# A change to a kernel

A Trainium2 kernel in raw Bass. Each change is traced through the code before it is run; then its result is given, and at the end why.

## The inputs

From the reference program:

~~~python
kernel_name = 'mk_decoder_postln_d1_seqx_r4_c392f3'
~~~

The reference program's inputs, by name, type and shape:

~~~text
x: float32 [2, 512, 1024]
ctx_4096: float32 [2, 1024, 1024]
L0_attn_Wq: float32 [1024, 1024]
L0_attn_Wk: float32 [1024, 1024]
L0_attn_Wv: float32 [1024, 1024]
L0_attn_Wo: float32 [1024, 1024]
L0_xattn_x1_scale: float32 [1]
L0_xattn_x1_zp: float32 [1]
L0_xattn_x2_scale: float32 [1]
L0_xattn_x2_zp: float32 [1]
L0_ffn_g_codes: int32 [2752, 1024]
L0_ffn_g_absmax: float32 [2752, 16]
L0_ffn_g_lora_a: float32 [1024, 16]
L0_ffn_g_lora_b: float32 [16, 2752]
L0_ffn_u_codes: int32 [2752, 1024]
L0_ffn_u_absmax: float32 [2752, 16]
L0_ffn_u_lora_a: float32 [1024, 16]
L0_ffn_u_lora_b: float32 [16, 2752]
L0_ffn_d_codes: int32 [1024, 2752]
L0_ffn_d_absmax: float32 [1024, 43]
L0_ffn_d_lora_a: float32 [2752, 16]
L0_ffn_d_lora_b: float32 [16, 1024]
~~~

## The kernel

This version passes the check below. Parts that the changes do not touch are left out, as marked.

~~~python
from contextlib import ExitStack
import numpy as np
import concourse.bass as bass
from concourse import mybir
ALU = mybir.AluOpType
ACT = mybir.ActivationFunctionType
AX_X = mybir.AxisListType.X
F32 = mybir.dt.float32
# ... lines 9 to 14 stand in the diff
TOK = B * S
TT = TOK // P
ST = S // P
KT = D // P
HEADS = 16
HD = D // HEADS
PAIRS = HEADS // 2
DFF = 2752
FT = -(-DFF // P)
FP = FT // 2
QB = 64
R = 16
NSRC = 1024
SLOTS = 4
EPS = 1e-5
MASKED = -1e30
ROUND = 1.5 * 2.0 ** 23
QMID = 128.0
NF4 = [-1.0, -0.6961928009986877, -0.5250730514526367, -0.39491748809814453, -0.28444138169288635,
# ... lines 34 to 40 stand in the diff
    hi = ctx.enter_context(nc.sbuf_tensor(f"{name}_hi", [P, SLOTS, BANK], F32R))
    lo = ctx.enter_context(nc.sbuf_tensor(f"{name}_lo", [P, SLOTS, BANK], F32R))
    return raw, hi, lo
def three_products(nc, out, a_hi, a_lo, b_hi, b_lo, start, stop):
    nc.tensor.matmul(out, a_hi, b_hi, start=start, stop=False)
    nc.tensor.matmul(out, a_hi, b_lo, start=False, stop=False)
    return nc.tensor.matmul(out, a_lo, b_hi, start=False, stop=stop)
def qkv_phase(nc, act_hi, act_lo, qkv, xT, w_qkv):
    NPASS = 3 * D // BANK
    with ExitStack() as ctx:
        x_raw = ctx.enter_context(nc.sbuf_tensor("x_raw", [P, 2, TOK], F32))
        w_raw, w_hi, w_lo = weight_split_slots(ctx, nc, "w_qkv")
        acc = ctx.enter_context(nc.psum_tensor("qkv_acc", [P, TT, BANK], F32))
        sem = lambda n: ctx.enter_context(nc.semaphore(n))
# ... lines 55 to 58 left out
        w_hi_done = sem("w_hi_done")
        w_lo_done = sem("w_lo_done")
# ... lines 61 to 66 left out
        def _(sp):
            for kt in range(KT):
                if kt >= 2:
                    sp.wait_ge(x_lo_done, kt - 1)
                sp.dma_start(x_raw[:, kt % 2, :], xT[kt]).then_inc(x_landed[kt % 2], 16)
        @block.gpsimd
        def _(pool):
            with pool.Fori(0, NPASS) as n:
                for kt in range(KT):
                    pool.wait_ge(w_lo_done, n * KT + (kt + 1))
                    pool.dma_start(w_raw[:, kt % SLOTS, :], w_qkv[bass.ds(n * KT + kt, 1)].rearrange("a p n -> p (a n)")
                                   ).then_inc(w_landed[kt % SLOTS], 16)
        def split_hi(act, n, kt):
            act.wait_ge(w_landed[kt % SLOTS], n * 32 + 16 * (kt // SLOTS + 1))
            act.wait_ge(w_used, n * KT + (kt + 1))
            nc.scalar.activation(w_hi[:, kt % SLOTS, :], w_raw[:, kt % SLOTS, :], ACT.Copy).then_inc(w_hi_done, 1)
        def split_lo(dve, n, kt):
            dve.wait_ge(w_hi_done, n * KT + (kt + 1))
            nc.vector.tensor_tensor(w_lo[:, kt % SLOTS, :], w_raw[:, kt % SLOTS, :],
                                    w_hi[:, kt % SLOTS, :].bitcast(F32), ALU.subtract).then_inc(w_lo_done, 1)
        @block.scalar
        def _(act):
            for kt in range(KT):
                act.wait_ge(x_landed[kt % 2], 16 * (kt // 2 + 1))
                nc.scalar.activation(act_hi[:, kt, :], x_raw[:, kt % 2, :], ACT.Copy).then_inc(x_hi_done, 1)
                if kt < SLOTS:
                    split_hi(act, 0, kt)
            def turn(n, last):
                for kt in range(SLOTS, KT):
                    split_hi(act, n, kt)
                if not last:
                    for kt in range(SLOTS):
                        split_hi(act, n + 1, kt)
                for t in range(0, TT, 2):
                    act.wait_ge(acc_done, n * TT + (t + 1))
                    nc.scalar.activation(qkv[:, t, bass.ds(n * BANK, BANK)], acc[:, t, :], ACT.Copy
                                         ).then_inc(even_out, 1)
# ... lines 104 to 107 left out
        def _(dve):
            dve.sem_inc(w_lo_done, SLOTS)
            for kt in range(KT):
                dve.wait_ge(x_hi_done, kt + 1)
                nc.vector.tensor_tensor(act_lo[:, kt, :], x_raw[:, kt % 2, :], act_hi[:, kt, :].bitcast(F32),
                                        ALU.subtract).then_inc(x_lo_done, 1)
                if kt < SLOTS:
                    split_lo(dve, 0, kt)
            def turn(n, last):
                for kt in range(SLOTS, KT):
                    split_lo(dve, n, kt)
                if not last:
                    for kt in range(SLOTS):
                        split_lo(dve, n + 1, kt)
                for t in range(1, TT, 2):
                    dve.wait_ge(acc_done, n * TT + (t + 1))
                    nc.vector.tensor_copy(qkv[:, t, bass.ds(n * BANK, BANK)], acc[:, t, :]).then_inc(odd_out, 1)
# ... lines 125 to 128 left out
        def _(pe):
            pe.sem_inc(w_used, SLOTS)
            pe.sem_inc(even_out, TT // 2)
            pe.sem_inc(odd_out, TT // 2)
            with pe.Fori(0, NPASS) as n:
                for kt in range(KT):
                    pe.wait_ge(x_lo_done, kt + 1)
                    pe.wait_ge(w_lo_done, n * KT + (kt + 1 + SLOTS))
# ... lines 137 to 144 left out
                    if kt == KT - 1:
                        last.then_inc(acc_done, 1)
                        pe.wait_ge(acc_done, n * TT + TT)
                        pe.sem_inc(w_used, 1)
                    else:
                        last.then_inc(w_used, 1)
def attention_phase(nc, act_hi, act_lo, qkv, ident, ident_r, mask_r, rope):
    UB = 2 + 8 * (PAIRS - 1) + 6
    CR = 2
    with ExitStack() as ctx:
        sb = lambda n, s, d=F32: ctx.enter_context(nc.sbuf_tensor(n, s, d))
        ps = lambda n, s: ctx.enter_context(nc.psum_tensor(n, s, F32))
        sem = lambda n: ctx.enter_context(nc.semaphore(n))
# ... lines 158 to 193 left out
        scale = float(HD) ** -0.5
        LAST = PAIRS - 1
# ... lines 196 to 199 left out
        def tile_units(b, hp, i):
            first = b * UB + 2 + hp * 8
# ... lines 202 to 220 left out
        def _(sp):
# ... lines 222 to 226 left out
        def _(pool):
# ... lines 228 to 230 left out
            def rotate(b, hp):
                for m in range(2):
                    it2 = (b * PAIRS + hp) * 2 + m
                    src = raw(m, b, hp)
# ... lines 235 to 249 left out
        def _(pe):
# ... lines 251 to 272 left out
            def turn_probs(b, hp, i):
                pe.wait_ge(diag_done, step(b, hp, i) + 1 + CR)
                first, units = tile_units(b, hp, i)
# ... lines 276 to 283 left out
            def values(b, hp, i):
                first, units = tile_units(b, hp, i)
# ... lines 286 to 289 left out
                for j in range(i + 1):
                    flat = lambda pt: pt[:, i % 2, j].rearrange("p h q -> p (h q)")
# ... lines 292 to 320 left out
        def _(act):
# ... lines 322 to 327 left out
            def exps(b, hp, i):
# ... lines 329 to 334 left out
                for h in range(2):
                    last = nc.scalar.activation(prob[:, i % 2, h, 0:n], score[:, i % 2, h, 0:n], ACT.Exp,
                                                bias=neg_max[:, i % 2, h:h + 1], scale=scale,
# ... lines 338 to 385 left out
        def _(dve):
# ... lines 387 to 417 left out
            def out_lo(b, hp):
                dve.wait_ge(out_hi_done, b * PAIRS + hp + 1 + CR)
                for h in range(2):
                    r = slice(h * HD, (h + 1) * HD)
                    part = lambda a: a[r, bass.ds(hp, 1), bass.ds(b * S, S)].rearrange("p a (t q) -> p a t q", t=ST)
                    last = nc.vector.tensor_tensor(part(act_lo), out_ps[r, :, h:h + 1].rearrange("p t a q -> p a t q"),
# ... lines 424 to 459 left out
        self.eng, self.sem, self.count = eng, sem, 0
# ... lines 461 to 464 left out
def row_stats(nc, dve, x, stats, mv):
    done = dve.chain
# ... lines 467 to 471 left out
        last = nc.vector.bn_aggr(mv[:, t], stats[:, t])
    done(last)
def inverse_root(nc, dve, mv, rstd, var_ready, root_done):
    done = dve.chain
# ... lines 476 to 485 left out
        self.eng, self.chain = eng, Chain(eng, sem)
def norm_tensors(ctx, nc, name):
    sb = lambda n, s: ctx.enter_context(nc.sbuf_tensor(f"{name}_{n}", s, F32))
    sem = lambda n: ctx.enter_context(nc.semaphore(f"{name}_{n}"))
    return (sb("stats", [P, TT, 2, 6]), sb("mv", [P, TT, 2]), sb("rstd", [P, 4, TT]),
            sem("chain"), sem("var_ready"), sem("root_done"))
# ... lines 492 to 496 left out
def output_phase(nc, act_hi, act_lo, x1, ctx_q, x, w_o, ctx_dram, scales, qc):
    NPASS = D // BANK
    NC = B * KT
    with ExitStack() as ctx:
# ... lines 501 to 503 left out
        stats, mv, rstd, chain, var_ready, root_done = norm_tensors(ctx, nc, "ln1")
        sem = lambda n: ctx.enter_context(nc.semaphore(n))
# ... lines 506 to 512 left out
        w_hi_done = sem("o_w_hi_done")
        w_lo_done = sem("o_w_lo_done")
# ... lines 515 to 520 left out
        def _(sp):
# ... lines 522 to 527 left out
        def _(pool):
# ... lines 529 to 548 left out
        def _(act):
# ... lines 550 to 556 left out
        def _(dve):
# ... lines 558 to 562 left out
            def split(u):
                dve.wait_ge(w_hi_done, u + 1)
                nc.vector.tensor_tensor(w_lo[:, u % SLOTS, :], w_raw[:, u % SLOTS, :],
                                        w_hi[:, u % SLOTS, :].bitcast(F32), ALU.subtract).then_inc(w_lo_done, 1)
# ... lines 567 to 584 left out
        def _(pe):
            for n in range(NPASS):
                for kt in range(KT):
                    u = n * KT + kt
                    pe.wait_ge(w_lo_done, u + 1)
# ... lines 590 to 597 left out
                    if kt == KT - 1:
                        pe.wait_ge(acc_done, (n + 1) * TT)
                        pe.sem_inc(w_used, 1)
                    else:
                        last.then_inc(w_used, 1)
def cross_phase(nc, x1, ctx_q, qc, ident, ident_b):
    with ExitStack() as ctx:
        sb = lambda n, s, d=F32: ctx.enter_context(nc.sbuf_tensor(n, s, d))
        sem = lambda n: ctx.enter_context(nc.semaphore(n))
# ... lines 607 to 614 left out
        stats, mv, rstd, chain, var_ready, root_done = norm_tensors(ctx, nc, "ln2")
# ... lines 616 to 639 left out
        def _(pool):
            nc.gpsimd.memset(ones[:], 1.0).then_inc(ones_set, 1)
        @block.tensor
        def _(pe):
# ... lines 644 to 662 left out
        def _(act):
            for t in range(TT):
                act.wait_ge(q_turned, t + 1)
                nc.scalar.activation(q1T[:, :, t * P:(t + 1) * P], turned[:, t % 2], ACT.Copy).then_inc(q_copied, 1)
            root_on_scalar(nc, act, rstd, var_ready, root_done)
        @block.vector
        def _(dve):
            v = Vec(dve, chain)
            for b in range(B):
                dve.wait_ge(col_done, b + 1)
                nc.vector.tensor_scalar(col_term[:, b], acc[:, b], qc[:, 6:7], None, ALU.mult).then_inc(col_out, 1)
# ... lines 674 to 686 left out
            def finish(t):
# ... lines 688 to 693 left out
                v.chain(nc.vector.scalar_tensor_tensor(out=x1[:, t], in0=y, scalar=qc[:, 8:9], in1=x1[:, t],
                                                       op0=ALU.mult, op1=ALU.add))
# ... lines 696 to 702 left out
            finish(TT - 1)
            row_stats(nc, v, x1, stats, mv)
            inverse_root(nc, v, mv, rstd, var_ready, root_done)
# ... lines 706 to 725 stand in the diff
        hi_done = sem("x_hi_copied")
        lo_done = sem("x_lo_copied")
        t_done = sem("t_done")
        t_low_done = sem("t_low_done")
        t_sum_done = sem("t_sum_done")
        t_hi_done = sem("t_hi_done")
        block = ctx.enter_context(nc.Block())
# ... lines 733 to 739 stand in the diff
                if t >= 2:
                    pe.wait_ge(lo_done, t - 1)
                for kt in range(KT):
                    last = nc.tensor.transpose(turned[:, t % 2, kt], x2[:, t, kt * P:(kt + 1) * P], ident[:])
                last.then_inc(turned_done, 1)
            pe.wait_ge(lo_done, TT)
            pe.wait_ge(a_lo_done, 1)
            for n in range(2):
                c = slice(n * BANK, (n + 1) * BANK)
                for kt in range(KT):
                    both = dict(out=t_ps[:, c], lhsT=a_split[:, kt], rhs=act_hi[:, kt, c])
                    if kt == 0:
                        nc.tensor.matmul(**both, start=True, stop=False)
                    nc.tensor.matmul(t_ps[0:R2, c], a_split[:, kt, 0:R2], act_lo[:, kt, c], start=False,
                                     stop=False, skip_group_check=True)
                    if kt:
                        last = nc.tensor.matmul(**both, start=False, stop=kt == KT - 1)
            last.then_inc(t_done, 1)
        @block.scalar
# ... lines 759 to 766 stand in the diff
            act.wait_ge(t_done, 1)
            nc.scalar.activation(t_low[:], t_ps[R2:2 * R2, :], ACT.Copy).then_inc(t_low_done, 1)
            act.wait_ge(t_sum_done, 1)
            for g in range(2):
# ... lines 771 to 780 stand in the diff
                nc.vector.tensor_tensor(act_lo[:, :, c], turned[:, t % 2], act_hi[:, :, c].bitcast(F32), ALU.subtract
                                        ).then_inc(lo_done, 1)
            dve.wait_ge(t_low_done, 1)
# ... lines 784 to 814 stand in the diff
        code_landed = [sem(f"code_landed{i}") for i in range(2)]
        scale_landed = [sem(f"scale_landed{i}") for i in range(2)]
# ... lines 817 to 824 stand in the diff
        w_ready = sem("w_ready")
        w_hi_done = sem("f_w_hi_done")
        w_lo_done = sem("f_w_lo_done")
        zero_set = sem("zero_set")
        ad_ready = sem("ad_ready")
        pool_passed = sem("pool_passed")
        g_done = sem("g_done")
# ... lines 832 to 888 stand in the diff
                    pool.sem_inc(pool_passed, 1)
                    nc.gpsimd.tensor_copy(b_split[:, e], b_raw[:, e]).then_inc(b_hi_done, 1)
                    pool.wait_ge(b_hi_done, p * 2 + (e + 1))
                    low = slice(2 * R, 4 * R)
                    nc.gpsimd.tensor_tensor(b_split[low, e], b_raw[low, e], b_split[low, e].bitcast(F32),
# ... lines 894 to 1081 stand in the diff
        y_added = sem("l_y_added")
        out_ready = sem("out_ready")
        stored = sem("stored")
        block = ctx.enter_context(nc.Block())
        @block.sync
        def _(sp):
            sp.dma_start(b_raw[:], lora_b).then_inc(b_landed, 16)
            for t in range(TT):
                sp.wait_ge(out_ready, t + 1)
                sp.dma_start(out[t * P:(t + 1) * P, :], y[:, t]).then_inc(stored, 16)
# ... lines 1092 to 1104 stand in the diff
                    pe.wait_ge(y_added, t - 1)
                for n in range(2):
                    c = slice(n * BANK, (n + 1) * BANK)
                    last = nc.tensor.matmul(y_ps[:, t % 2, c], td[:, t * P:(t + 1) * P], b_split[:, c],
                                            start=True, stop=True)
                last.then_inc(y_done, 1)
        @block.vector
        def _(dve):
# ... lines 1113 to 1119 stand in the diff
            for t in range(TT):
                dve.wait_ge(y_done, t + 1)
                nc.vector.tensor_tensor(y[:, t], y[:, t], y_ps[:, t % 2], ALU.add).then_inc(y_added, 1)
            dve.wait_ge(y_added, TT)
# ... lines 1124 to 1127 left out
def constants_phase(nc, ident, ident_b, ident_r, mask_r):
    with nc.semaphore("const_step") as step, nc.sbuf_tensor("mask", [P, P], F32) as mask, nc.Block() as block:
        @block.gpsimd
        def _(pool):
            nc.gpsimd.memset(ident[:], 0.0).then_inc(step, 1)
# ... lines 1133 to 1142 left out
def program(nc, xT, x, w_qkv, w_o, ctx_dram, rope, s1, z1, s2, z2, codes, scales, gu_lora_a, gu_lora_b, d_lora_a,
            d_lora_b, out):
    with ExitStack() as ctx:
        sb = lambda n, s, d=F32: ctx.enter_context(nc.sbuf_tensor(n, s, d))
        act_hi = sb("act_hi", [P, KT, TOK], F32R)
        act_lo = sb("act_lo", [P, KT, TOK], F32R)
        ident = sb("ident", [P, P])
        ident_b = sb("ident_b", [P, P], BF16)
        with nc.sbuf_tensor("ident_r", [P, P], F32R) as ident_r, nc.sbuf_tensor("mask_r", [P, P], F32R) as mask_r:
            constants_phase(nc, ident, ident_b, ident_r, mask_r)
            with nc.sbuf_tensor("qkv", [P, TT, 3 * D], F32) as qkv:
                qkv_phase(nc, act_hi, act_lo, qkv, xT, w_qkv)
                attention_phase(nc, act_hi, act_lo, qkv, ident, ident_r, mask_r, rope)
        x1 = sb("x1", [P, TT, D])
        with nc.sbuf_tensor("ctx_q", [P, B * KT, NSRC], BF16) as ctx_q, nc.sbuf_tensor("qc", [P, 16], F32) as qc:
# ... lines 1158 to 1168 stand in the diff
    cs = np.stack([np.cos(ang), np.sin(ang)]).astype(np.float32)
    cs = np.repeat(cs, 2, axis=2)
    return cs.reshape(2, ST, P, HD).transpose(2, 0, 1, 3)
def kernel(**inputs):
    import concourse.bacc as _bacc
    from concourse.bass_utils import run_bass_kernel_spmd as _run
    g = {k: np.asarray(v) for k, v in inputs.items()}
    f = {k[7:]: v for k, v in g.items() if k.startswith("L0_ffn_")}
    pad = FT * P - DFF
    x = g["x"].reshape(TOK, D)
# ... lines 1179 to 1189 left out
    codes = pairs([up_codes(f["g_codes"]), up_codes(f["u_codes"]),
# ... lines 1191 to 1193 left out
    scales = np.stack([pairs([gs[b], us[b], d_scales[b]]) for b in range(2)])
# ... lines 1195 to 1198 left out
    arrays = {
        "in_xT": x.T.reshape(KT, P, TOK),
        "in_x": x,
        "in_w_qkv": np.concatenate([tiles(g["L0_attn_W" + c]) for c in "qkv"]),
        "in_w_o": tiles(g["L0_attn_Wo"]),
        "in_ctx": g["ctx_4096"].reshape(B * KT, P, NSRC),
        "in_rope": rope_table(),
        "in_s1": g["L0_xattn_x1_scale"], "in_z1": g["L0_xattn_x1_zp"],
        "in_s2": g["L0_xattn_x2_scale"], "in_z2": g["L0_xattn_x2_zp"],
        "in_codes": codes,
# ... lines 1209 to 1215 stand in the diff
    nc = _bacc.Bacc("TRN2", target_bir_lowering=False, num_devices=1)
    args = [nc.dram_tensor(k, v.shape, mybir.dt.from_np(v.dtype), kind="ExternalInput").ap() for k, v in arrays.items()]
    out = nc.dram_tensor("out", (TOK, D), F32, kind="ExternalOutput").ap()
    program(nc, *args, out)
    r = _run(nc, [arrays], core_ids=[0])
    return r.results[0]["out"].reshape(B, S, D)
~~~

## The check

Each version is built for the chip and then run in the instruction-level simulator with its race detector on. The run must end, and the outputs must be finite and agree with the reference within bounds. A version can fail by a data race, a semaphore race, a deadlock, NaN or inf, wrong values, a read of memory that it has not written, or a refusal by the build. The simulator fills memory that was never written with NaN and refuses most reads of bytes that still belong to an earlier tile. The race detector takes semaphore waits and drains, with what follows from them, as order. Queue order serves between TensorE's matmuls and transposes, except in the row-tile case below; on another engine it does not order a compute instruction's write after an earlier compute instruction's read, whatever the distance. It also counts as data races, when nothing orders them, two engines on one PSUM bank and 32-partition quadrant, reads included; two matmuls from different row tiles of one tiling mode into one bank and quadrant; and two Pool instructions in which different Q7 cores both read or both write the same 16 partitions, the cores being counted from each operand's start partition. A wait on an engine's compute instruction covers its earlier compute instructions. Most reads of SBUF or PSUM bytes last written under another tensor's name are refused, padding included.

## Change 1, to the kernel above

~~~diff
--- before.py
+++ after.py
@@ -9,6 +9,7 @@
 F32R = mybir.dt.float32r
 BF16 = mybir.dt.bfloat16
 I32 = mybir.dt.int32
+I16 = mybir.dt.int16
 P = 128
 BANK = 512
 B, S, D = 2, 512, 1024
@@ -34,7 +35,7 @@
        -0.18477343022823334, -0.09105003625154495, 0.0, 0.07958029955625534, 0.16093020141124725,
        0.2461123019456863, 0.33791524171829224, 0.44070982933044434, 0.5626170039176941,
        0.7229568362236023, 1.0]
-LADDER = [(k, -NF4[k] * 4.0 ** k) if k < 7 else (k, NF4[k] * 2.0 ** (5 - 2 * (k - 8))) for k in range(2, 16, 2)]
+LADDER = [(k, -NF4[k] * 4.0 ** k) if k < 7 else (k, NF4[k] * 2.0 ** (5 - 2 * (k - 8))) for k in (1, 3, 5, 8, 10, 12, 14)]
 NL = len(LADDER)
 def weight_split_slots(ctx, nc, name):
     raw = ctx.enter_context(nc.sbuf_tensor(f"{name}_raw", [P, SLOTS, BANK], F32))
@@ -706,20 +707,18 @@
             for t in range(TT):
                 last = normalize(nc, x1[:, t], x1[:, t], mv, rstd, t)
             v.chain(last)
-def turn_phase(nc, act_hi, act_lo, x2, ident, lora_t, ad, lora_a, d_lora_a):
+def turn_phase(nc, act_hi, act_lo, x2, ident, lora_t, lora_a):
     R2 = 2 * R
     with ExitStack() as ctx:
         sb = lambda n, s, d=F32: ctx.enter_context(nc.sbuf_tensor(n, s, d))
         sem = lambda n: ctx.enter_context(nc.semaphore(n))
         a_raw = sb("a_raw", [P, KT, R2])
         a_split = sb("a_split", [P, KT, 2 * R2], F32R)
-        ad_raw = sb("ad_raw", [P, FT, R])
         t_low = sb("t_low", [R2, TOK])
         t_sum = sb("t_sum", [R2, TOK])
         turned = ctx.enter_context(nc.psum_tensor("x_turned", [P, 2, KT, P], F32))
         t_ps = ctx.enter_context(nc.psum_tensor("t_ps", [2 * R2, TOK], F32))
         a_landed = sem("a_landed")
-        ad_landed = sem("ad_landed")
         a_hi_done = sem("a_hi_done")
         a_lo_done = sem("a_lo_done")
         turned_done = sem("x_turned_done")
@@ -733,7 +732,6 @@
         @block.sync
         def _(sp):
             sp.dma_start(a_raw[:], lora_a.rearrange("(k p) r -> p k r", p=P)).then_inc(a_landed, 16)
-            sp.dma_start(ad_raw[:], d_lora_a.rearrange("(k p) r -> p k r", p=P)).then_inc(ad_landed, 16)
         @block.tensor
         def _(pe):
             for t in range(TT):
@@ -759,8 +757,6 @@
         def _(act):
             act.wait_ge(a_landed, 16)
             nc.scalar.activation(a_split[:, :, 0:R2], a_raw[:], ACT.Copy).then_inc(a_hi_done, 1)
-            act.wait_ge(ad_landed, 16)
-            nc.scalar.activation(ad[:, :, 0:R], ad_raw[:], ACT.Copy).then_inc(a_hi_done, 1)
             for t in range(TT):
                 act.wait_ge(turned_done, t + 1)
                 nc.scalar.activation(act_hi[:, :, t * P:(t + 1) * P], turned[:, t % 2], ACT.Copy).then_inc(hi_done, 1)
@@ -771,10 +767,9 @@
                 nc.scalar.activation(lora_t[g * R2:(g + 1) * R2, :], t_sum[:], ACT.Copy).then_inc(t_hi_done, 1)
         @block.vector
         def _(dve):
-            dve.wait_ge(a_hi_done, 2)
+            dve.wait_ge(a_hi_done, 1)
             nc.vector.tensor_tensor(a_split[:, :, R2:2 * R2], a_raw[:], a_split[:, :, 0:R2].bitcast(F32),
                                     ALU.subtract).then_inc(a_lo_done, 1)
-            nc.vector.tensor_tensor(ad[:, :, R:2 * R], ad_raw[:], ad[:, :, 0:R].bitcast(F32), ALU.subtract)
             for t in range(TT):
                 dve.wait_ge(hi_done, t + 1)
                 c = slice(t * P, (t + 1) * P)
@@ -784,31 +779,30 @@
             nc.vector.tensor_tensor(t_sum[:], t_ps[0:R2, :], t_low[:], ALU.add).then_inc(t_sum_done, 1)
             dve.wait_ge(t_hi_done, 1)
             nc.vector.tensor_tensor(lora_t[2 * R2:3 * R2, :], t_sum[:], lora_t[0:R2, :].bitcast(F32), ALU.subtract)
-def ffn_phase(nc, act_hi, act_lo, y, td_ps, lora_t, ad, codes, scales, lora_b):
-    NU = 6
+def ffn_phase(nc, act_hi, act_lo, y, td_ps, lora_t, codes, scales, lora_b, d_lora_a):
     R6 = 6 * R
     W = D
+    ST2 = 2 * NL
+    C = 2
+    LAST = FP - 1
     with ExitStack() as ctx:
         sb = lambda n, s, d=F32: ctx.enter_context(nc.sbuf_tensor(n, s, d))
         ps = lambda n, s: ctx.enter_context(nc.psum_tensor(n, s, F32))
         sem = lambda n: ctx.enter_context(nc.semaphore(n))
         code = sb("code", [P, 2, W], I32)
-        pos = sb("pos", [P, W], I32)
-        term = sb("term", [P, 3, W])
-        value = sb("value", [P, W])
+        neg = sb("neg", [P, 2, W], I16)
+        pos = sb("pos", [P, 2, W], I16)
+        term = sb("term", [P, 2, 2, W])
+        value = sb("value", [P, 2, W])
         weight = sb("weight", [P, 2, W])
-        gu_hi = sb("gu_hi", [P, 2, KT, P], F32R)
-        gu_lo = sb("gu_lo", [P, 2, KT, P], F32R)
-        d_hi = sb("d_hi", [P, 2, D], F32R)
-        d_lo = sb("d_lo", [P, 2, D], F32R)
-        h = sb("h", [P, TOK])
-        h_hi = sb("h_hi", [P, 2, TOK], F32R)
-        h_lo = sb("h_lo", [P, 2, TOK], F32R)
+        gu_hi = sb("gu_hi", [P, 4, KT, P], F32R)
+        gu_lo = sb("gu_lo", [P, 4, KT, P], F32R)
+        d_w = sb("d_w", [P, 2, D])
+        h = sb("h", [P, 2, TOK])
         b_raw = sb("b_raw", [R6, 2, 2 * P])
         b_split = sb("b_split", [R6, 2, 2 * P], F32R)
-        ad_now = sb("ad_now", [P, 2, 2 * R], F32R)
-        zero = sb("ffn_zero", [P, 2 * R], F32R)
-        zero_f = sb("ffn_zero_f", [P, 2 * R])
+        ad_now = sb("ad_now", [P, 2, 2 * R])
+        zero = sb("ffn_zero", [P, TT * 2 * R])
         g_ps = ps("g_ps", [P, TOK])
         u_ps = ps("u_ps", [P, TOK])
         y_ps = ps("y_ps", [P, 2, BANK])
@@ -817,8 +811,7 @@
         b_landed = [sem(f"b_landed{i}") for i in range(2)]
         b_hi_done = sem("b_hi_done")
         b_ready = sem("b_ready")
-        pos_ready = sem("pos_ready")
-        neg_ready = sem("neg_ready")
+        ladders = sem("ladders")
         pos_fixed = sem("pos_fixed")
         term_ready = sem("term_ready")
         step_done = sem("step_done")
@@ -832,57 +825,49 @@
         u_done = sem("u_done")
         relu_done = sem("relu_done")
         h_done = sem("h_done")
-        h_hi_done = sem("h_hi_done")
-        h_lo_done = sem("h_lo_done")
         y_done = sem("y_done")
         y_added = sem("y_added")
         d_used = sem("d_used")
         block = ctx.enter_context(nc.Block())
-        NS = NL + 1
-        LAST = FP - 1
         def wait(eng, sem, value):
             if not isinstance(value, int) or value > 0:
                 eng.wait_ge(sem, value)
         @block.sync
         def _(sp):
-            for s in (g_done, u_done, relu_done, h_done, h_hi_done, h_lo_done, y_done, y_added, d_used):
-                sp.sem_inc(s, 1)
-            def load_codes(n, k):
-                sp.dma_start(code[:, k % 2, :].rearrange("p (a n) -> p a n", a=1),
-                             codes[bass.ds(n, 1)].rearrange("a p n -> p a n")).then_inc(code_landed[k % 2], 16)
-            def load_scales(n, k):
+            for s in (g_done, u_done, relu_done, h_done, y_done, y_added, d_used):
+                sp.sem_inc(s, C)
+            def load_codes(n, a):
+                sp.dma_start(code[:, a:a + 1, :], codes[bass.ds(n, 1)].rearrange("a p n -> p a n")
+                             ).then_inc(code_landed[a], 16)
+            def load_scales(n, a):
                 for b in range(2):
                     src = scales[b, bass.ds(n, 1)].broadcast_to([QB, W])
-                    sp.dma_start(weight[b * QB:(b + 1) * QB, k % 2, :], src).then_inc(scale_landed[k % 2], 16)
-            def turn(p, ks):
-                for k in ks:
-                    n = p * NU + k
-                    if not (p is LAST and k + 1 == NU):
-                        wait(sp, w_lo_done, n)
-                        load_scales(n + 1, k + 1)
-                    if not (p is LAST and k + 2 >= NU):
-                        wait(sp, step_done, n * NS + 4)
-                        load_codes(n + 2, k + 2)
-            load_codes(0, 0)
-            load_codes(1, 1)
-            load_scales(0, 0)
-            turn(0, range(NU))
+                    sp.dma_start(weight[b * QB:(b + 1) * QB, a, :], src).then_inc(scale_landed[a], 16)
+            def turn(p, duos):
+                for d in duos:
+                    duo = p * 3 + d
+                    for a in range(2):
+                        wait(sp, ladders, duo * 4 + 2 * (a + 1))
+                        load_codes((duo + 1) * 2 + a, a)
+                    for a in range(2):
+                        if d < 2:
+                            wait(sp, w_lo_done, p * 4 + (2 * d + a + 1))
+                        else:
+                            wait(sp, w_ready, duo * 2 + (a + 1))
+                        load_scales((duo + 1) * 2 + a, a)
+            for a in range(2):
+                load_codes(a, a)
+                load_scales(a, a)
+            turn(0, range(3))
             with sp.Fori(1, LAST) as p:
-                turn(p, range(NU))
-            turn(LAST, range(NU))
+                turn(p, range(3))
+            turn(LAST, range(2))
         @block.gpsimd
         def _(pool):
-            nc.gpsimd.memset(zero_f[:], 0.0).then_inc(zero_set, 1)
-            pool.wait_ge(zero_set, 1)
-            nc.gpsimd.tensor_copy(zero[:], zero_f[:]).then_inc(zero_set, 1)
+            nc.gpsimd.memset(zero[:], 0.0).then_inc(zero_set, 1)
             with pool.Fori(0, FP) as p:
-                pool.wait_ge(d_used, p + 1)
-                pool.sem_inc(pool_passed, 1)
-                nc.gpsimd.tensor_copy(ad_now[:], ad[:, bass.ds(p * 2, 2), :]).then_inc(ad_ready, 1)
-                pool.wait_ge(ad_ready, p + 1)
-                pool.sem_inc(pool_passed, 1)
                 for e in range(2):
-                    pool.wait_ge(u_done, p * 2 + (e - 1 if e else 0) + 1)
+                    pool.wait_ge(u_done, p * 2 + e - 1 + C)
                     pool.dma_start(b_raw[:, e:e + 1, :], lora_b[bass.ds(p * 2 + e, 1)].rearrange("a r n -> r a n")
                                    ).then_inc(b_landed[e], 16)
                     pool.wait_ge(b_landed[e], p * 16 + 16)
@@ -894,188 +879,190 @@
                                             ALU.subtract).then_inc(b_ready, 1)
                     pool.wait_ge(b_ready, p * 2 + (e + 1))
                     pool.sem_inc(pool_passed, 1)
-        def slot(k):
-            if k < 4:
-                return (t[:, k % 2].rearrange("p k n -> p (k n)") for t in (gu_hi, gu_lo))
-            return (t[:, k - 4] for t in (d_hi, d_lo))
-        def unit_of(p, k):
-            return (p, k) if k >= 0 else (p - 1, k + NU)
+                pool.wait_ge(d_used, p + C)
+                pool.dma_start(ad_now[:], d_lora_a[bass.ds(p, 1)].rearrange("a p e r -> p (a e) r")
+                               ).then_inc(ad_ready, 16)
         @block.scalar
         def _(act):
+            def make_ladders(p, d):
+                duo = p * 3 + d
+                for a in range(2):
+                    act.wait_ge(code_landed[a], 16 * (duo + 1))
+                    if a == 0:
+                        wait(act, term_ready, duo * ST2)
+                    nc.scalar.activation(neg[:, a], code[:, a], ACT.Copy, scale=-256.0, bias=-129 * 128.0
+                                         ).then_inc(ladders, 1)
+                    nc.scalar.activation(pos[:, a], code[:, a], ACT.Copy, scale=256.0, bias=-7 * 256.0
+                                         ).then_inc(ladders, 1)
+            def make_terms(p, d, extra=None):
+                duo = p * 3 + d
+                for j, (first, scale) in enumerate(LADDER):
+                    if extra and j in extra:
+                        extra[j]()
+                    for a in range(2):
+                        back = (2 * (j - 2) + a + 1) if j >= 2 else (a - 1 if j == 0 else a - 3)
+                        wait(act, step_done, duo * ST2 + back)
+                        if j == 0:
+                            wait(act, ladders, duo * 4 + (2 * a + 1))
+                        if first == 8:
+                            wait(act, pos_fixed, duo * 2 + (a + 1))
+                        src = (neg if first < 8 else pos)[:, a].bitcast(BF16)
+                        nc.scalar.activation(term[:, a, j % 2], src, ACT.Copy, scale=scale).then_inc(term_ready, 1)
             def split_hi(p, k):
-                wait(act, w_ready, p * NU + (k + 1))
-                if k in (0, 2):
-                    wait(act, g_done, p * 2 + (k // 2 + 1))
-                elif k in (1, 3):
-                    wait(act, u_done, p * 2 + (k // 2 + 1))
-                else:
-                    wait(act, d_used, p + 1)
-                hi, _ = slot(k)
-                nc.scalar.activation(hi, weight[:, k % 2], ACT.Copy).then_inc(w_hi_done, 1)
+                wait(act, w_ready, p * 6 + (k + 1))
+                wait(act, u_done if k % 2 else g_done, p * 2 + (k // 2 - 1 + C))
+                nc.scalar.activation(gu_hi[:, k].rearrange("p k n -> p (k n)"), weight[:, k % 2], ACT.Copy
+                                     ).then_inc(w_hi_done, 1)
             def relu(p, e):
-                wait(act, g_done, p * 2 + (e + 2))
-                wait(act, h_lo_done, p * 2 + (e + 1))
-                nc.scalar.activation(h[:], g_ps[:], ACT.Relu).then_inc(relu_done, 1)
-            def split_h(p, e):
-                wait(act, h_done, p * 2 + (e + 2))
-                wait(act, d_used, p + 1)
-                nc.scalar.activation(h_hi[:, e], h[:], ACT.Copy).then_inc(h_hi_done, 1)
-            def unit(p, k, before=(), tail=(), end=()):
-                n = p * NU + k
-                act.wait_ge(code_landed[k % 2], p * (NU * 8) + 16 * (k // 2 + 1))
-                wait(act, term_ready, n * NL)
-                c = code[:, k % 2]
-                nc.scalar.activation(pos[:], c, ACT.Copy, scale=2.0 ** 24, bias=-7 * 2.0 ** 24).then_inc(pos_ready, 1)
-                wait(act, pos_ready, n + 1)
-                nc.scalar.activation(c, c, ACT.Copy, scale=-2.0 ** 24, bias=-129 * 2.0 ** 23).then_inc(neg_ready, 1)
-                for f in before:
-                    f()
-                for j, (first, scale) in enumerate(LADDER):
-                    wait(act, step_done, n * NS + (j - 1 if j >= 3 else (0, -2, -1)[j]))
-                    if j == 0:
-                        wait(act, neg_ready, n + 1)
-                    if first == 8:
-                        wait(act, pos_fixed, n + 1)
-                    src = (c if first < 7 else pos[:]).bitcast(F32)
-                    nc.scalar.activation(term[:, j % 3], src, ACT.Copy, scale=scale).then_inc(term_ready, 1)
-                for f in end:
-                    f()
-            unit(0, 0)
-            unit(0, 1, before=[lambda: split_hi(0, 0)])
-            def turn(p, last):
-                unit(p, 2, before=[lambda: split_hi(p, 1)], end=[lambda: relu(p, 0)])
-                unit(p, 3, before=[lambda: split_hi(p, 2)])
-                unit(p, 4, before=[lambda: split_hi(p, 3), lambda: split_h(p, 0)], end=[lambda: relu(p, 1)])
-                unit(p, 5, before=[lambda: split_hi(p, 4)])
-                if last:
-                    split_hi(p, 5)
-                    split_h(p, 1)
-                else:
-                    unit(p + 1, 0, before=[lambda: split_hi(p, 5), lambda: split_h(p, 1)])
-                    unit(p + 1, 1, before=[lambda: split_hi(p + 1, 0)])
+                wait(act, g_done, p * 2 + (e + 1 + C))
+                wait(act, d_used, p + C)
+                nc.scalar.activation(h[:, e], g_ps[:], ACT.Relu).then_inc(relu_done, 1)
+            def three_duos(p, extra_first):
+                make_ladders(p, 0)
+                make_terms(p, 0, extra_first)
+                make_ladders(p, 1)
+                split_hi(p, 0)
+                split_hi(p, 1)
+                make_terms(p, 1)
+                make_ladders(p, 2)
+                split_hi(p, 2)
+                split_hi(p, 3)
+                make_terms(p, 2, {5: lambda: relu(p, 0)})
+            three_duos(0, None)
             with act.Fori(0, LAST) as p:
-                turn(p, False)
-            turn(LAST, True)
+                three_duos(p + 1, {4: lambda: relu(p, 1)})
+            relu(LAST, 1)
         @block.vector
         def _(dve):
+            def fix_pos(p, d):
+                duo = p * 3 + d
+                for a in range(2):
+                    wait(dve, ladders, duo * 4 + (2 * a + 2))
+                    nc.vector.tensor_scalar(pos[:, a].bitcast(BF16), pos[:, a].bitcast(BF16), -2.0 ** -100, 2.0 ** 120,
+                                            ALU.max, ALU.mult).then_inc(pos_fixed, 1)
+            def chain(p, d, adds=(), first_add=0):
+                duo = p * 3 + d
+                adds = list(adds)
+                done = 0
+                for j, (first, _) in enumerate(LADDER):
+                    for a in range(2):
+                        wait(dve, term_ready, duo * ST2 + (2 * j + a + 1))
+                        if j == 0:
+                            wait(dve, w_ready, duo * 2)
+                            nc.vector.tensor_scalar(value[:, a], term[:, a, 0], NF4[first + 1], NF4[0],
+                                                    ALU.min, ALU.max).then_inc(step_done, 1)
+                        else:
+                            wait(dve, step_done, duo * ST2 + (2 * (j - 1) + a + 1))
+                            nc.vector.scalar_tensor_tensor(out=value[:, a], in0=term[:, a, j % 2],
+                                                           scalar=NF4[first + 1], in1=value[:, a],
+                                                           op0=ALU.min, op1=ALU.max).then_inc(step_done, 1)
+                        done += 1
+                        if adds and done > first_add:
+                            adds.pop(0)()
+                for a in range(2):
+                    wait(dve, scale_landed[a], 32 * (duo + 1))
+                    wait(dve, step_done, duo * ST2 + (ST2 - 1 + a))
+                    if d == 2:
+                        wait(dve, d_used, p + C)
+                    nc.vector.tensor_tensor(d_w[:, a] if d == 2 else weight[:, a], weight[:, a], value[:, a], ALU.mult
+                                            ).then_inc(w_ready, 1)
+                for f in adds:
+                    f()
             def split_lo(p, k):
-                wait(dve, w_hi_done, p * NU + (k + 1))
-                hi, lo = slot(k)
-                nc.vector.tensor_tensor(lo, weight[:, k % 2], hi.bitcast(F32), ALU.subtract).then_inc(w_lo_done, 1)
+                wait(dve, w_hi_done, p * 4 + (k + 1))
+                flat = lambda t: t[:, k].rearrange("p k n -> p (k n)")
+                nc.vector.tensor_tensor(flat(gu_lo), weight[:, k % 2], flat(gu_hi).bitcast(F32), ALU.subtract
+                                        ).then_inc(w_lo_done, 1)
             def make_h(p, e):
-                wait(dve, relu_done, p * 2 + (e + 2))
-                wait(dve, u_done, p * 2 + (e + 2))
-                nc.vector.tensor_tensor(h[:], h[:], u_ps[:], ALU.mult).then_inc(h_done, 1)
-            def split_h(p, e):
-                wait(dve, h_hi_done, p * 2 + (e + 2))
-                nc.vector.tensor_tensor(h_lo[:, e], h[:], h_hi[:, e].bitcast(F32), ALU.subtract).then_inc(h_lo_done, 1)
+                wait(dve, relu_done, p * 2 + (e + 1 + C))
+                wait(dve, u_done, p * 2 + (e + 1 + C))
+                nc.vector.tensor_tensor(h[:, e], h[:, e], u_ps[:], ALU.mult).then_inc(h_done, 1)
             def add_y(p, i):
-                wait(dve, y_done, p * (2 * TT) + (i + 2))
+                wait(dve, y_done, p * (2 * TT) + (i + 1 + C))
                 o = y[:, i // 2, (i % 2) * BANK:(i % 2 + 1) * BANK]
                 nc.vector.tensor_tensor(o, o, y_ps[:, i % 2], ALU.add).then_inc(y_added, 1)
-            def unit(p, k, after_first=(), adds=()):
-                n = p * NU + k
-                adds = list(adds)
-                wait(dve, pos_ready, n + 1)
-                wait(dve, neg_ready, n + 1)
-                nc.vector.tensor_scalar(pos[:].bitcast(F32), pos[:].bitcast(F32), -2.0 ** -100, 2.0 ** 120,
-                                        ALU.max, ALU.mult).then_inc(pos_fixed, 1)
-                wait(dve, w_ready, n)
-                nc.vector.tensor_scalar(value[:], code[:, k % 2].bitcast(F32), NF4[1], None, ALU.min
-                                        ).then_inc(step_done, 1)
-                for j, (first, _) in enumerate(LADDER):
-                    wait(dve, term_ready, n * NL + (j + 1))
-                    wait(dve, step_done, n * NS + (j + 1))
-                    nc.vector.scalar_tensor_tensor(out=value[:], in0=term[:, j % 3], scalar=NF4[first + 1],
-                                                   in1=value[:], op0=ALU.min, op1=ALU.max).then_inc(step_done, 1)
-                    if j == 0:
-                        for f in after_first:
-                            f()
-                    elif adds:
-                        adds.pop(0)()
-                for f in adds:
-                    f()
-                wait(dve, scale_landed[k % 2], p * (NU * 16) + 32 * (k // 2 + 1))
-                wait(dve, step_done, n * NS + NS)
-                nc.vector.tensor_tensor(weight[:, k % 2], weight[:, k % 2], value[:], ALU.mult).then_inc(w_ready, 1)
-            unit(0, 0)
-            unit(0, 1, after_first=[lambda: split_lo(0, 0)])
-            def turn(p, last):
-                y_adds = [lambda i=i: add_y(p, i) for i in range(2 * TT)]
-                unit(p, 2, after_first=[lambda: split_lo(p, 1)])
-                unit(p, 3, after_first=[lambda: split_lo(p, 2)])
+            def three_duos(p, middle, adds):
+                fix_pos(p, 0)
+                chain(p, 0)
+                fix_pos(p, 1)
+                split_lo(p, 0)
+                split_lo(p, 1)
+                middle()
+                chain(p, 1, adds[:TT], ST2 - TT)
+                fix_pos(p, 2)
+                split_lo(p, 2)
+                split_lo(p, 3)
+                chain(p, 2, adds[TT:])
+            three_duos(0, lambda: None, [])
+            with dve.Fori(0, LAST) as p:
                 make_h(p, 0)
-                unit(p, 4, after_first=[lambda: split_lo(p, 3), lambda: split_h(p, 0)])
-                unit(p, 5, after_first=[lambda: split_lo(p, 4)])
-                make_h(p, 1)
-                if last:
-                    split_lo(p, 5)
-                    split_h(p, 1)
-                    for f in y_adds:
-                        f()
-                else:
-                    unit(p + 1, 0, after_first=[lambda: split_lo(p, 5), lambda: split_h(p, 1)], adds=y_adds[:NL])
-                    unit(p + 1, 1, after_first=[lambda: split_lo(p + 1, 0)], adds=y_adds[NL:])
-            with dve.Fori(0, LAST) as p:
-                turn(p, False)
-            turn(LAST, True)
+                three_duos(p + 1, lambda: make_h(p, 1), [lambda i=i: add_y(p, i) for i in range(2 * TT)])
+            make_h(LAST, 0)
+            make_h(LAST, 1)
+            for i in range(2 * TT):
+                add_y(LAST, i)
         @block.tensor
         def _(pe):
-            pe.wait_ge(zero_set, 2)
             halves = [slice(n * BANK, (n + 1) * BANK) for n in range(2)]
-            for c in halves:
-                nc.tensor.matmul(td_ps[:, c], zero[:], act_hi[:, 0, c], start=True, stop=False)
+            td_flat = td_ps[:].rearrange("p t r -> p (t r)")
+            pe.wait_ge(zero_set, 1)
+            nc.tensor.matmul(td_flat, zero[:, 0:P], zero[:], start=True, stop=False)
             def up(p, e, g):
                 k = 2 * e + (0 if g else 1)
-                pe.wait_ge(w_lo_done, p * NU + (k + 1))
-                pe.wait_ge(relu_done if g else h_done, p * 2 + (e + 1))
+                wait(pe, w_lo_done, p * 4 + (k + 1))
+                wait(pe, relu_done if g else h_done, p * 2 + (e + C))
                 out = g_ps if g else u_ps
                 for c in halves:
                     for kt in range(KT):
-                        three_products(nc, out[:, c], gu_hi[:, k % 2, kt], gu_lo[:, k % 2, kt],
+                        three_products(nc, out[:, c], gu_hi[:, k, kt], gu_lo[:, k, kt],
                                        act_hi[:, kt, c], act_lo[:, kt, c], kt == 0, False)
                     if g:
-                        pe.wait_ge(b_ready, p * 2 + (e + 1))
+                        wait(pe, b_ready, p * 2 + (e + 1))
                     cols = slice(0, P) if g else slice(P, 2 * P)
                     last = nc.tensor.matmul(out[:, c], b_split[:, e, cols], lora_t[:, c], start=False, stop=True)
                 last.then_inc(g_done if g else u_done, 1)
             def down(p):
-                pe.wait_ge(h_lo_done, p * 2 + 3)
-                pe.wait_ge(ad_ready, p + 1)
-                for e in range(2):
-                    for c in halves:
-                        nc.tensor.matmul(td_ps[:, c], ad_now[:, e], h_hi[:, e, c], start=False, stop=False,
-                                         skip_group_check=True)
-                        nc.tensor.matmul(td_ps[0:R, c], ad_now[:, e, 0:R], h_lo[:, e, c], start=False, stop=False,
-                                         skip_group_check=True)
-                pe.wait_ge(w_lo_done, p * NU + NU)
+                wait(pe, h_done, p * 2 + (2 + C))
+                wait(pe, ad_ready, p * 16 + 16)
+                wait(pe, w_ready, p * 6 + 6)
                 for i in range(2 * TT):
-                    pe.wait_ge(y_added, p * (2 * TT) + max(i - 1, 0) + 1)
+                    wait(pe, y_added, p * (2 * TT) + (i - 1 + C))
                     t, n = slice(i // 2 * P, (i // 2 + 1) * P), halves[i % 2]
                     for e in range(2):
-                        last = three_products(nc, y_ps[:, i % 2], h_hi[:, e, t], h_lo[:, e, t],
-                                              d_hi[:, e, n], d_lo[:, e, n], e == 0, e == 1)
+                        if i % 2:
+                            nc.tensor.matmul(td_ps[:, i // 2], h[:, e, t], ad_now[:, e], start=False, stop=False,
+                                             skip_group_check=True)
+                        last = nc.tensor.matmul(y_ps[:, i % 2], h[:, e, t], d_w[:, e, n], start=e == 0, stop=e == 1)
                     last.then_inc(y_done, 1)
-                pe.wait_ge(y_done, p * (2 * TT) + (2 * TT + 1))
+                wait(pe, y_done, p * (2 * TT) + (2 * TT + C))
                 pe.sem_inc(d_used, 1)
-            with pe.Fori(0, FP) as p:
-                for e in range(2):
-                    up(p, e, True)
-                    up(p, e, False)
+            up(0, 0, True)
+            with pe.Fori(0, LAST) as p:
+                up(p, 0, False)
+                up(p, 1, True)
+                up(p, 1, False)
+                up(p + 1, 0, True)
                 down(p)
-            for c in halves:
-                nc.tensor.matmul(td_ps[:, c], zero[:], act_hi[:, 0, c], start=False, stop=True)
-def last_phase(nc, y, td_ps, lora_b, out):
+            up(LAST, 0, False)
+            up(LAST, 1, True)
+            up(LAST, 1, False)
+            down(LAST)
+            nc.tensor.matmul(td_flat, zero[:, 0:P], zero[:], start=False, stop=True)
+def last_phase(nc, y, td_ps, ident, lora_b, out):
     R2, R6 = 2 * R, 6 * R
     with ExitStack() as ctx:
         sb = lambda n, s, d=F32: ctx.enter_context(nc.sbuf_tensor(n, s, d))
         sem = lambda n: ctx.enter_context(nc.semaphore(n))
+        td_rows = sb("td_rows", [P, TT, R2])
         td = sb("td", [R6, TOK], F32R)
         b_raw = sb("bd_raw", [R6, D])
         b_split = sb("bd_split", [R6, D], F32R)
         stats, mv, rstd, chain, var_ready, root_done = norm_tensors(ctx, nc, "ln3")
+        td_turned = ctx.enter_context(nc.psum_tensor("td_turned", [R2, TOK], F32))
         y_ps = ctx.enter_context(nc.psum_tensor("yl_ps", [P, 2, D], F32))
         b_landed = sem("bd_landed")
+        rows_done = sem("td_rows_done")
+        turned_done = sem("td_turned_done")
         hi_done = sem("l_hi_done")
         lo_done = sem("l_lo_done")
         y_done = sem("l_y_done")
@@ -1092,13 +1079,19 @@
             sp.wait_ge(stored, 16 * TT)
         @block.scalar
         def _(act):
-            for g in range(2):
-                nc.scalar.activation(td[g * R2:(g + 1) * R2, :], td_ps[:], ACT.Copy).then_inc(hi_done, 1)
+            nc.scalar.activation(td_rows[:], td_ps[:], ACT.Copy).then_inc(rows_done, 1)
             act.wait_ge(b_landed, 16)
             nc.scalar.activation(b_split[:], b_raw[:], ACT.Copy).then_inc(hi_done, 1)
+            act.wait_ge(turned_done, 1)
+            for g in range(2):
+                nc.scalar.activation(td[g * R2:(g + 1) * R2, :], td_turned[:], ACT.Copy).then_inc(hi_done, 1)
             root_on_scalar(nc, act, rstd, var_ready, root_done)
         @block.tensor
         def _(pe):
+            pe.wait_ge(rows_done, 1)
+            for t in range(TT):
+                last = nc.tensor.transpose(td_turned[:, t * P:(t + 1) * P], td_rows[:, t], ident[:])
+            last.then_inc(turned_done, 1)
             pe.wait_ge(lo_done, 2)
             for t in range(TT):
                 if t >= 2:
@@ -1113,7 +1106,7 @@
             v = Vec(dve, chain)
             dve.wait_ge(hi_done, 3)
             low = slice(R2, 2 * R2)
-            nc.vector.tensor_tensor(td[2 * R2:3 * R2, :], td_ps[:], td[0:R2, :].bitcast(F32), ALU.subtract
+            nc.vector.tensor_tensor(td[2 * R2:3 * R2, :], td_turned[:], td[0:R2, :].bitcast(F32), ALU.subtract
                                     ).then_inc(lo_done, 1)
             nc.vector.tensor_tensor(b_split[low], b_raw[low], b_split[low].bitcast(F32), ALU.subtract
                                     ).then_inc(lo_done, 1)
@@ -1158,11 +1151,10 @@
             output_phase(nc, act_hi, act_lo, x1, ctx_q, x, w_o, ctx_dram, (s1, z1, s2, z2), qc)
             cross_phase(nc, x1, ctx_q, qc, ident, ident_b)
         lora_t = sb("lora_t", [6 * R, TOK], F32R)
-        ad = sb("ad", [P, FT, 2 * R], F32R)
-        turn_phase(nc, act_hi, act_lo, x1, ident, lora_t, ad, gu_lora_a, d_lora_a)
-        td_ps = ctx.enter_context(nc.psum_tensor("td_ps", [2 * R, TOK], F32))
-        ffn_phase(nc, act_hi, act_lo, x1, td_ps, lora_t, ad, codes, scales, gu_lora_b)
-        last_phase(nc, x1, td_ps, d_lora_b, out)
+        turn_phase(nc, act_hi, act_lo, x1, ident, lora_t, gu_lora_a)
+        td_ps = ctx.enter_context(nc.psum_tensor("td_ps", [P, TT, 2 * R], F32))
+        ffn_phase(nc, act_hi, act_lo, x1, td_ps, lora_t, codes, scales, gu_lora_b, d_lora_a)
+        last_phase(nc, x1, td_ps, ident, d_lora_b, out)
 def rope_table():
     inv = (1.0 / 10000.0 ** (np.arange(0, HD, 2, dtype=np.float32) / HD)).astype(np.float32)
     ang = np.arange(S, dtype=np.float32)[:, None] * inv[None]
@@ -1209,7 +1201,7 @@
         "in_scales": scales,
         "in_gu_lora_a": np.concatenate([f["g_lora_a"], f["u_lora_a"]], axis=1),
         "in_gu_lora_b": gu_b,
-        "in_d_lora_a": np.pad(f["d_lora_a"], ((0, pad), (0, 0))),
+        "in_d_lora_a": np.pad(f["d_lora_a"], ((0, pad), (0, R))).reshape(FP, 2, P, 2 * R).transpose(0, 2, 1, 3),
         "in_d_lora_b": np.concatenate([f["d_lora_b"]] * 6),
     }
     arrays = {k: np.ascontiguousarray(v) for k, v in arrays.items()}
~~~

### Trace

1. Hunks, in order.
- I16 is added. LADDER's keys become 1, 3, 5, 8, 10, 12, 14 (NL = 7 as before).
- turn_phase loses ad, ad_raw and ad_landed. DVE waits a_hi_done 1.
- ffn_phase works in duos: neg/pos I16, term [P,2,2,W], value per slot, four gu slots, d_w and h in F32, ad_now by DMA, zero [P,256]. New semaphore ladders; C = 2; PE loop rotated.
- td_ps becomes [P,TT,32]. down puts tokens on partitions, with fp32 matmuls.
- last_phase copies td_ps to td_rows, transposes to td_turned, then splits.
- Host: d_lora_a padded to 32 columns and reshaped.

2. Ladder values. neg = -256c - 16512. At c = 0 this is 0xBF80, bf16 -1; each code subtracts 256, a factor 1/4, so neg = -4^-c and the term is NF4[k]·4^(k-c).
- j = 0, k = 1: c = 0 gives -2.78, raised to NF4[0]; c = 1 gives NF4[1]; c = 2 gives -0.174, cut to NF4[2].
- k = 3: c = 2 gives -1.58, below -0.525, so the old value stays; c = 3 and c = 4 give NF4[3] and NF4[4].
- k = 5: c = 4 gives -0.74 and keeps; c = 6 gives NF4[6].
- pos = 256c - 1792. c = 6 is 0xFF00 = -2^127, finite; c = 7 is 0; c = 8 is 0x0100 = 2^-125, normal. After max and the 2^120 product: -2^20, 0, 2^-5.
- k = 8: c = 7 gives max(0, NF4[6]) = 0 = NF4[7]; c = 9 gives 0.318, cut to NF4[9]. k = 14: c = 15 is cut to 1.0, and c = 13 gives 0.18, which leaves 0.5626.
All sixteen codes come out; int16 holds -20352.

3. term slots. j = 0 writes slot 0, last read by the previous duo's j = 6, whose step_done is 13+a+1-1 within that duo, hence back = a-1. j = 1 needs j = 5, back = a-3. j ≥ 2 needs 2(j-2)+a+1. All match the code. For duo 0 those of j = 0 and j = 1 are non-positive and skipped. DVE's pos write was already awaited through pos_fixed. The value chain waits for the preceding step on the same a, and j = 0 waits for w_ready duo*2.

4. SP. ladders rises 1, 2, 3, 4 in the order neg0, pos0, neg1, pos1, so `duo * 4 + 2 * (a + 1)` covers both reads of code[a]. Scale reload: for d < 2 it waits for w_lo_done p*4+2d+a+1, after both splits; for d = 2 for w_ready duo*2+a+1, because the product goes to d_w. Last turn: range(2) at p = 10 loads duo 32, units 64 and 65 of 66.

5. Does the rotated order deadlock? Trip p = 0: three_duos(0) needs only initial counts; up(0,0,True) gives g_done 3; relu(0,0) waits 3 and d_used 2. DVE then runs make_h(0,0), waiting relu_done 3 and u_done 3. ACT's relu(0,1) sits at j = 4 of duo 3 and waits g_done 4, which needs relu_done 3. make_h(0,1) is in `middle()`, before chain(1,1). up(1,0,True) waits relu_done 4 and w_lo_done 5, both ahead of chain(1,1). down(0) then waits h_done 4, ad_ready 16, w_ready 6. The first eight adds follow steps 7 to 14 of chain(1,1), the rest steps 1 to 8 of chain(1,2).

6. relu(1,0) sits before j = 5 of chain(1,2)'s terms and waits d_used 3, thus all of down(0). The last add is popped after step 8, needing terms through j = 3 only. ACT has issued those. The later `wait(dve, d_used, p + C)` stands after all adds. Pool waits d_used p+2 at the end of iteration p, then serves b for p+1; down(p-1) precedes up(p+1,0,True) on PE. A middle trip repeats this with p added. Last: p = 9 runs three_duos(10); relu(LAST,1), both make_h, and sixteen adds follow down(LAST). No cycle remains.

7. Buffer reuse. gu slot k: split_hi(1,0) waits g_done 3 = up(0,0,True); split_hi(1,2) waits 4; the odd slots use u_done. gu_lo follows through w_hi_done. h[:, e] is rewritten after d_used p+2, that is down(p-1). y_ps slot i%2 waits y_added p*16+i+1, so add i-2 is done. The same wait orders add_y(p,i) after the previous pass's add on the same y columns. b_raw[:,1] at p = 1 waits u_done 4. ad_now is refilled after d_used.

8. Initial increments by SP: can another increment meet an early wait? split_hi(0,1) waits u_done 1 before PE can raise it; up(0,0,True) waits relu_done 2 before any relu. Each PE, ACT or DVE increment stands behind SP's 2, so the counts are unambiguous.

9. td. zero[:,0:P] times zero writes [128,256] with start=True, setting bits on every td_ps column; each odd i then adds h^T·ad_now into its own 32 columns. Operands are F32 on both sides, K = 128, N = 32, 256 or 512. The Trainium skill's PSUM page says a first_mm clears its whole 2 KiB bank. td_ps takes 1 KiB, so g_ps must start in another bank and its 512-column outputs must not straddle. How raw psum_tensor places a 1 KiB tensor is not printed; this stays a residual doubt. With bank padding, ffn uses 1+2+2+2 = 7 banks and last_phase 1+2+4 = 7.

10. Host and tail. The reshape gives (11,128,2,32); `a p e r -> p (a e) r` yields [128,2,32], 16 columns zero. td rows 0-15 and 32-47 are hi and 64-79 lo; rows 16-31 and their copies are zero. Against b_split this leaves hi·hi + hi·lo + lo·hi. hi_done reaches 3 (b_split and two copies). DVE reads td_turned after that wait, so it does not meet ACT on the bank. td_rows and td_turned are fully written before being read; ident is live in program's context.

11. Space, bytes per partition. Outside: 32768·3 + 512 + 256 + 4096 = 103168. ffn: code 8192, neg and pos 8192, term 16384, value and weight 16384, gu 32768, d_w and h 16384, b 4096, ad_now 256, zero 1024 = 103680. Sum 206848 against about 212800 usable: it fits with about 6000 spare.

12. turn_phase: ACT raises a_hi_done once and DVE waits 1. The removed ad wait leaves no waiter behind.

13. Weighing: no fault was found. The riskiest new access is the reuse of h and d_w by the next pass, closed by `pe.wait_ge`-style waits on y_done before `pe.sem_inc(d_used, 1)`. The unsettled point is bank placement after the 1 KiB td_ps. A pass is forecast.

Verdict before the run: it passes the check (chance of passing: 77 in 100).

### Result

The version passed the check.

## Why change 1 passed

A near version deadlocked:

~~~text
DeadlockException: Deadlock detected!
simulate(): machine quiescent with 42 timeline(s) still parked — deadlock:
  core 0 I-3741: parked on SemWait { wait: SyncWait { sync_type: semaphore, id: 184, ant_name: Some("step_done"), wait_mode: sem_ge_reg, wait_value: None, wait_reg: Some("Activation_tmp_3738") }, receive_overhead_ns: 8 }
  core 0 I-4202: parked on SemWait { wait: SyncWait { sync_type: semaphore, id: 195, ant_name: Some("y_done"), wait_mode: sem_ge_reg, wait_value: None, wait_reg: Some("DVE_tmp_4199") }, receive_overhead_ns: 7 }
[cut]
~~~

From that version to this one:

~~~diff
--- before.py
+++ after.py
@@ -867,7 +867,4 @@
             nc.gpsimd.memset(zero[:], 0.0).then_inc(zero_set, 1)
             with pool.Fori(0, FP) as p:
-                pool.wait_ge(d_used, p + C)
-                pool.dma_start(ad_now[:], d_lora_a[bass.ds(p, 1)].rearrange("a p e r -> p (a e) r")
-                               ).then_inc(ad_ready, 16)
                 for e in range(2):
                     pool.wait_ge(u_done, p * 2 + e - 1 + C)
@@ -883,4 +880,7 @@
                     pool.wait_ge(b_ready, p * 2 + (e + 1))
                     pool.sem_inc(pool_passed, 1)
+                pool.wait_ge(d_used, p + C)
+                pool.dma_start(ad_now[:], d_lora_a[bass.ds(p, 1)].rearrange("a p e r -> p (a e) r")
+                               ).then_inc(ad_ready, 16)
         @block.scalar
         def _(act):
~~~

The easiest break is Pool's place in the rotated PE loop, where `up(p + 1, 0, True)` precedes `down(p)`. That up call waits `b_ready` at (p+1)*2+1, so Pool must serve b for p+1 before down(p) has raised `d_used`.

In the near version Pool's iteration began with `pool.wait_ge(d_used, p + C)`. At p = 1 this needs 3, and SP's initial count is 2, so down(0) must finish first. PE stands before down(0), in up(1,0,True), waiting for `b_ready` 3, which Pool supplies only after that wait. PE and Pool block each other.

The message shows the followers: DVE is parked on `y_done` (I-4202), likely `add_y(0, 0)` after the seventh step of chain(1,1). ACT is parked on `step_done` (I-3741), likely at j = 5, a = 1, since its count needs an eighth step. The printed part names neither Pool nor PE; their cycle follows from the code and from the two-hunk difference.

In the passing version the wait and the `ad_now` load stand after the b loop. Iteration 0's wait of 2 is met at once; iteration 1 serves b, then waits 3. In general p+2 means down(p-1), which PE runs before up(p+1,0,True). The rule is the code's own semaphore counts. The same counts would hang a chip (not run).

The trace in hindsight. The forecast was right. Step 6 decided it: "Pool waits d_used p+2 at the end of iteration p, then serves b for p+1; down(p-1) precedes up(p+1,0,True) on PE."

Step 5 is false in "three_duos(0) needs only initial counts": ACT's copy runs relu(0,0) before j = 5 of its third duo, and that call waits `g_done` 3 against an initial 2. The step itself then supplies that increment from up(0,0,True), so its conclusion stands. Its list of waits for up(1,0,True) also leaves out `b_ready` 3, the one that hung the near version.

Step 6 is false where it lets relu(LAST,1), both make_h and the sixteen adds follow down(LAST). down(LAST) waits `h_done` 24, so relu(LAST,1) and both make_h come before it, and from i = 2 on its `y_added` waits interleave it with the adds; no cycle arises from this.

Step 13 ranked the reuse of h and d_w highest; the near version shows that Pool's order was the tighter place. Step 9's doubt about bank placement rested on unprinted allocation; the pass settles it for the simulator.

To carry over. When a loop is rotated so that an engine starts part of trip p+1 before finishing trip p, check each helper engine's per-trip order: a wait on the end of trip p must not stand ahead of what the early part of p+1 needs.
